# A change to a kernel

A Trainium2 kernel in raw Bass. Each change is traced through the code before it is run; then its result is given, and at the end why.

## The inputs

From the reference program:

~~~python
kernel_name = 'mk_adaln_d1_jaxref_r8_9d657c'
~~~

The reference program's inputs, by name, type and shape:

~~~text
L0_attn_x: float32 [16, 256, 256]
L0_attn_wq_codes: float32 [256, 2048]
L0_attn_wq_scales: float32 [8, 2048]
L0_attn_bq: float32 [2048]
L0_attn_wk_codes: float32 [256, 2048]
L0_attn_wk_scales: float32 [8, 2048]
L0_attn_bk: float32 [2048]
L0_attn_wv_codes: float32 [256, 2048]
L0_attn_wv_scales: float32 [8, 2048]
L0_attn_bv: float32 [2048]
L0_attn_wo_codes: float32 [2048, 256]
L0_attn_wo_scales: float32 [64, 256]
L0_attn_bo: float32 [256]
L0_ffn_W_fc: float32 [1024, 256]
L0_ffn_W_proj: float32 [256, 1024]
L0_c: float32 [16, 256]
L0_wmod: float32 [256, 1536]
~~~

## The kernel

This version passes the check below. Parts that the changes do not touch are left out, as marked.

~~~python
from contextlib import ExitStack
import numpy as np
import concourse.bass as bass
from concourse import mybir
F32 = mybir.dt.float32
F32R = mybir.dt.float32r
BF16 = mybir.dt.bfloat16
ALU = mybir.AluOpType
ACT = mybir.ActivationFunctionType
AX = mybir.AxisListType
P = 128
SA, CA1, GA, SB, CB1, GB, GABO = range(7)
NMOD = 7
def build_adaln_block(nc, x, wq_codes, wq_scales, bq, wk_codes, wk_scales, bk, wv_codes, wv_scales, bv,
                      wo_codes, wo_scales, bo, w_fc, w_proj, c, wmod, out):
    B, S, D = x.shape
    FEAT = wq_codes.shape[1]
    HD = 128
    H = FEAT // HD
    HID = w_fc.shape[0]
    BLOCK = D // wq_scales.shape[0]
    GROUP = 64
    DC = D // P
    NB = 2
    PAIRS = B // NB
    T = NB * S
    TC = T // P
    QC = S // P
    HC = HID // P
    VG = 2
# ... lines 31 to 33 left out
    WB = 512
    NST = 3
    NFW = 3
    TP = 2 * HID * D // P // WB
    ctx = ExitStack()
    with ctx:
        base = (int(nc.sbuf_base) + 31) // 32 * 32
        top = [base]
        def at(name, shape, dt, offset):
            return nc.alloc_sbuf_tensor_at(name, shape, dt, offset=offset)
# ... lines 44 to 56 left out
        hT = [own(f"hT_{p}", [P, DC, T], F32R) for p in ("hi", "lo")]
        qT = [own(f"qT_{p}", [P, T], F32R) for p in ("hi", "lo")]
        kT = [own(f"kT_{p}", [P, T], F32R) for p in ("hi", "lo")]
        pT0 = top[0]
        pT = [[own(f"pT_{p}{s}", [P, T], F32R) for s in range(NB)] for p in ("hi", "lo")]
        prob = [own(f"prob{s}", [P, QC, S], F32) for s in range(NB)]
        oT = [own(f"oT_{p}", [P, T], F32R) for p in ("hi", "lo")]
# ... lines 64 to 70 stand in the diff
        sq = [own(f"sq{b}", [P, T], F32) for b in range(2)]
        sq_sum = own("sq_sum", [P, T], F32)
        fc_c = [own(f"fc_c{b}", [P, DC, P], F32R) for b in range(NFW)]
        pj_c = [own(f"pj_c{b}", [P, D], F32R) for b in range(NFW)]
# ... lines 75 to 84 left out
        mod_ln1 = own("mod_ln1", [P, NMOD * DC, NB], F32)
        mod_y = own("mod_y", [P, NMOD * DC, NB], F32)
# ... lines 87 to 93 left out
        after = [ffn0]
# ... lines 95 to 99 left out
        w_stage = [over(f"w_stage{b}", [P, WB], F32) for b in range(NST)]
        s_stage = [over(f"s_stage{b}", [P, WB], F32) for b in range(NST)]
# ... lines 102 to 114 left out
        wmod2 = [at(f"wmod2_{k}", [P, 6 * D - M1], F32, wmod_at + DC * M1 * 4 + k * (6 * D - M1) * 4)
                 for k in range(DC)]
        assert wmod_at + DC * 6 * D * 4 <= ffn_end
        c_t = at("c_t", [B, D], F32, pT0)
# ... lines 119 to 124 stand in the diff
        a_ps, b_ps = bank("a_ps"), bank("b_ps")
        s_ps = [bank(f"s_ps{s}") for s in range(NB)]
        t_ps = bank("t_ps")
        o_ps = bank("o_ps")
        fc_dram = nc.dram_tensor("fc_dram", (HC, P, DC * P), F32, kind="Internal").ap()
        pj_dram = nc.dram_tensor("pj_dram", (HC, P, D), F32, kind="Internal").ap()
# ... lines 131 to 136 stand in the diff
        mod_ps_ready = sem("mod_ps_ready"); mod2_ps_ready = sem("mod2_ps_ready"); mod_set = sem("mod_set")
        bq_set = sem("bq_set")
        t_bf = sem("t_bf"); t_dve = sem("t_dve"); t_sg = sem("t_sg"); t_abs = sem("t_abs"); t_q = sem("t_q")
        t_sc = sem("t_sc"); t_gt = sem("t_gt"); t_tr = sem("t_tr")
        t_ev = sem("t_ev"); t_out = sem("t_out")
        w_prod = sem("w_prod"); w_hi = sem("w_hi"); w_lo = sem("w_lo")
        q_ready = sem("q_ready"); k_ready = sem("k_ready"); v_ready = sem("v_ready")
# ... lines 144 to 147 left out
        pT_ready = sem("pT_ready"); pT_hi = sem("pT_hi"); pT_lo = sem("pT_lo")
        o_ready = sem("o_ready"); o_hi = sem("o_hi"); o_lo = sem("o_lo")
        wo_done = sem("wo_done")
        xin_loaded = sem("xin_loaded"); xres_loaded = sem("xres_loaded")
        ln_self = [sem(f"ln_self{k}") for k in range(3)]
        var_ready = [sem(f"var_ready{k}") for k in range(3)]
        rstd_ready = [sem(f"rstd_ready{k}") for k in range(3)]
# ... lines 155 to 160 stand in the diff
        yT_act = sem("yT_act"); yT_dve = sem("yT_dve"); ytr_ready = sem("ytr_ready"); x1_done = sem("x1_done")
        fc_in = [sem(f"fc_in{b}") for b in range(NFW)]
        pj_in = [sem(f"pj_in{b}") for b in range(NFW)]
        f1_ready = sem("f1_ready"); relu_done = sem("relu_done"); sq_done = sem("sq_done")
        r_hi = sem("r_hi"); r_lo = sem("r_lo"); h4_done = sem("h4_done"); sum_done = sem("sum_done")
        f2_done = sem("f2_done"); ms_ready = sem("ms_ready")
        zT_act = sem("zT_act"); zT_dve = sem("zT_dve"); ztr_ready = sem("ztr_ready")
        out_ready = sem("out_ready"); out_stored = sem("out_stored")
        x_pairs = x.rearrange("(p s) (c t) d -> p t (s c) d", s=NB, t=P)
        out_pairs = out.rearrange("(p s) (c t) d -> p t (s c) d", s=NB, t=P)
        def wait(eng, semaphore, value):
            if isinstance(value, int) and value <= 0:
                return
# ... lines 174 to 200 stand in the diff
            sp.dma_start(c_t[:, :], c).then_inc(c_in, 16)
            sp.dma_start(x_in[:, :, :], x_pairs[0]).then_inc(xin_loaded, 16)
# ... lines 203 to 229 stand in the diff
            for k in range(DC):
# ... lines 231 to 237 stand in the diff
                        sp.wait_ge(mod2_ps_ready, 1)
                    else:
                        sp.wait_ge(t_bf, k - 1)
                    sp.dma_start(tern[k % 2][:, :].rearrange("p (r n) -> p r n", r=2),
                                 tern_source(k)).then_inc(tern_in, 16)
                k = h - 3
                if 0 <= k < TP:
                    sp.wait_ge(t_ev, k + 1)
                    dst, n = (fc_dram, k) if k < TP // 2 else (pj_dram, k - TP // 2)
                    sp.dma_start(dst[2 * n:2 * n + 2].rearrange("c p n -> p c n"),
                                 ternT[:, :].rearrange("p (c n) -> p c n", c=2)).then_inc(t_out, 16)
            def load_x_res(p):
                sp.dma_start(x_res[:, :, :], x_pairs[p]).then_inc(xres_loaded, 16)
            def load_x_in(p):
# ... lines 252 to 266 stand in the diff
                sp.wait_ge(out_stored, 16 * (p + 1))
            sp.wait_ge(w_lo, len(blocks))
            sp.wait_ge(t_tr, TP)
            sp.wait_ge(t_out, 16 * TP)
# ... lines 271 to 279 left out
        def _(pool):
# ... lines 281 to 283 left out
            pool.wait_ge(const_set, 3)
# ... lines 285 to 293 stand in the diff
                pool.tensor_tensor(rstd[k][:, :], veps[k][:, :], neg_half[:, :], ALU.pow).then_inc(rstd_ready[k], 1)
            def ternary(k):
# ... lines 296 to 298 left out
                pool.tensor_tensor(g, g, tsc[:, :].unsqueeze(2).to_broadcast([P, NG, GROUP]),
                                   ALU.mult).then_inc(t_q, 1)
# ... lines 301 to 309 stand in the diff
                    pool.wait_ge(inv_ready, NB * (N0 + h) + s + 1)
                    pool.tensor_tensor(prob[s][:, :, :], prob[s][:, :, :],
                                       row_inv[:, s, :].unsqueeze(2).to_broadcast([P, QC, S]),
                                       ALU.mult).then_inc(norm_done, 1)
            def ffn(p):
                for n in range(1, HC):
# ... lines 316 to 324 stand in the diff
                slot(0, h)
                if 0 <= h - 2 < TP:
# ... lines 327 to 335 stand in the diff
                        rstd_of(1, i + 1)
            for h in range(CUT, H):
# ... lines 338 to 351 stand in the diff
                wait(act, t_q, 2 * k)
                wait(act, t_gt, k)
                act.activation(tern_bf[:, :], tern[k % 2][:, :], ACT.Copy).then_inc(t_bf, 1)
                act.wait_ge(t_bf, k + 1)
# ... lines 356 to 369 stand in the diff
                act.activation(qT[0][:, :], a_ps[:, :], ACT.Identity,
                               bias=bqs[:, h % H:h % H + 1]).then_inc(q_hi, 1)
            def split_k(N0, h):
                act.wait_ge(k_ready, N0 + h + 1)
                act.activation(kT[0][:, :], b_ps[:, :], ACT.Identity,
                               bias=bks[:, h % H:h % H + 1]).then_inc(k_hi, 1)
# ... lines 376 to 380 left out
            def split_o(N0, h):
                act.wait_ge(o_ready, NB * (N0 + h) + 2)
                wait(act, wo_done, N0 + h)
                act.activation(oT[0][:, :], o_ps[:, :], ACT.Identity,
                               bias=bvs[:, h % H:h % H + 1]).then_inc(o_hi, 1)
# ... lines 386 to 389 left out
            def softmax_exp(N0, h, s):
                act.wait_ge(max_ready, NB * (N0 + h) + s + 1)
                wait(act, pT_ready, NB * (N0 + h - 1) + s + 1)
                for q in range(QC):
                    e = act.activation(prob[s][:, q, :], s_ps[s][:, q * S:(q + 1) * S], ACT.Exp,
                                       bias=neg_max[:, s, q:q + 1], accum_out=row_sum[:, s, q:q + 1])
                e.then_inc(exp_done, 1)
            def slot(N0, h, fill=True, first=None, second=None, gap=lambda n: None):
                if fill:
                    split_v(N0, h)
                if h >= 2:
                    split_o(N0, h - 2)
                if first:
                    first()
                if h >= 1:
                    split_p(N0, h - 1, 0)
                if fill:
                    softmax_exp(N0, h, 0)
                gap(0)
                if second:
                    second()
                gap(1)
                if h >= 1:
                    split_p(N0, h - 1, 1)
# ... lines 414 to 420 stand in the diff
                act.wait_ge(ln_lo[0], DC * ln1_count)
                for s in range(NB):
                    act.activation(vecT[:, 0, s * S:(s + 1) * S], y_ps[0][:, s * S:(s + 1) * S], ACT.Identity,
# ... lines 424 to 441 stand in the diff
                    act.activation(vecT[:, 0, s * S:(s + 1) * S], a_ps[:, s * S:(s + 1) * S], ACT.Copy,
                                   scale=mod_y[:, GB * DC, s:s + 1]).then_inc(zT_act, 1)
            for j in range(FIRST):
                split_weights(j)
            ln1_T(0)
            act.wait_ge(bq_set, 1)
# ... lines 448 to 464 stand in the diff
                        after_y(i, i + 2)
            N0 = H * (PAIRS - 1)
            for h in range(CUT, H + 1):
                slot(N0, h, fill=h < H)
                if h < H - 1:
                    split_q(N0, h + 1)
# ... lines 471 to 477 stand in the diff
            dve.wait_ge(cexp, 1)
            dve.tensor_scalar(c_e[:, :], c_e[:, :], 1.0, None, ALU.add).then_inc(csilu, 1)
            dve.wait_ge(csilu, 1)
            dve.reciprocal(c_s[:, :], c_e[:, :]).then_inc(csilu, 1)
            dve.wait_ge(csilu, 2)
# ... lines 483 to 489 stand in the diff
                dve.memset(wait_here[:, :], 0.0)
                for t in range(TC):
                    dve.bn_aggr(mv[k][:, t, :], stats[k][:, t, :]).then_inc(ln_self[k], 1)
                dve.wait_ge(ln_self[k], (2 * TC) * (p + 1))
                dve.tensor_scalar(veps[k][:, :], mv[k][:, :, 1], LN_EPS, None, ALU.add).then_inc(var_ready[k], 1)
            def ln_apply(k, p, tile, dst):
                dve.wait_ge(rstd_ready[k], p + 1)
                for t in range(TC):
                    e = dve.tensor_scalar(dst[:, t, :], tile[:, t, :], mv[k][:, t, 0:1], rstd[k][:, t:t + 1],
                                          ALU.subtract, ALU.mult)
# ... lines 500 to 512 stand in the diff
                return dve.tensor_copy(dst[:, :, :], mod[:, p, :, :])
# ... lines 514 to 555 left out
            def ternary(k):
# ... lines 557 to 570 left out
                dve.tensor_tensor(tg, tg, tcut[:, :].unsqueeze(2).to_broadcast([P, NG, GROUP]),
                                  ALU.is_gt).then_inc(t_gt, 1)
            def ternary_out(k):
# ... lines 574 to 587 stand in the diff
                                      ALU.subtract).then_inc(ln_lo[k], 1)
            def split_q(N0, h):
                dve.wait_ge(q_hi, N0 + h + 1)
                dve.scalar_tensor_tensor(qT[1][:, :], a_ps[:, :], bqs[:, h % H:h % H + 1], qT[0][:, :].bitcast(F32),
                                         ALU.add, ALU.subtract).then_inc(q_lo, 1)
# ... lines 593 to 609 left out
            def row_max(N0, h, s):
                dve.wait_ge(scores_ready, NB * (N0 + h) + s + 1)
                wait(dve, exp_done, NB * (N0 + h - 1) + s + 1)
                dve.tensor_reduce(neg_max[:, s, :], s_ps[s][:, :].rearrange("p (q k) -> p q k", q=QC), AX.X,
                                  ALU.max, negate=True).then_inc(max_ready, 1)
            def row_inverse(N0, h, s):
# ... lines 616 to 622 stand in the diff
                    if h >= 2:
                        split_o(N0, h - 2)
                    first()
                if fill:
                    row_max(N0, h, 0)
                if h >= 2 and not first:
                    split_o(N0, h - 2)
                if h >= 1:
                    split_p(N0, h - 1, 0)
                if second:
# ... lines 633 to 638 stand in the diff
                gap(0)
                if fill:
                    row_inverse(N0, h, 1)
                gap(1)
                if proj:
                    split_q(N0, h + 1)
                gap(2)
                if proj:
                    split_k(N0, h + 1)
                gap(3)
# ... lines 649 to 657 left out
            def residual(p):
                dve.wait_ge(ytr_ready, p + 1)
                dve.wait_ge(xres_loaded, 16 * (p + 1))
# ... lines 661 to 679 stand in the diff
                dve.wait_ge(sum_done, (HC - 1) * (p + 1))
                for s in range(NB):
# ... lines 682 to 687 stand in the diff
            def finish(p):
                dve.wait_ge(ztr_ready, p + 1)
                dve.wait_ge(rstd_ready[2], p + 1)
                for t in range(TC):
# ... lines 692 to 701 stand in the diff
            dve.wait_ge(bq_set, 1)
            split_q(0, 0)
            split_k(0, 0)
# ... lines 705 to 722 stand in the diff
                        ln_apply(0, i + 1, x_in, x_in)
                    if h == H:
                        set_mod_y(i)
# ... lines 726 to 731 stand in the diff
                slot(N0, h, fill=h < H, proj=h < H - 1)
            split_o(N0, H - 1)
# ... lines 734 to 742 stand in the diff
            PARTS = ((0, 0), (0, 1), (1, 0))
# ... lines 744 to 842 left out
            def out_proj(N0, h, p):
# ... lines 844 to 847 left out
                for d in range(DC):
                    for n, (a, b) in enumerate(PARTS):
                        mm = pe.matmul(y_ps[d][:, :], wo[a][:, h % H, d * P:(d + 1) * P], oT[b][:, :],
# ... lines 851 to 865 stand in the diff
                    q_proj(N0, h + 1)
                if h >= 1:
                    transpose_p(N0, h - 1, 1)
# ... lines 869 to 874 stand in the diff
                    k_proj(N0, h + 1)
                    p_times_v(N0, h - 1, 1)
                    v_proj(N0, h + 1)
                    return
                if free_b:
                    free_b()
                if proj:
                    k_proj(N0, h + 1)
                if h >= 1:
                    p_times_v(N0, h - 1, 0)
                if proj:
                    v_proj(N0, h + 1)
# ... lines 887 to 892 stand in the diff
                        pe.wait_ge(sq_done, HC * p + n - 1)
                    for d in range(DC):
                        for b in range(2):
                            mm = pe.matmul(s_ps[n % 2][:, :], fc_c[n % NFW][:, d, :], h2T[b][:, d, :],
                                           start=d == 0 and b == 0, stop=d == DC - 1 and b == 1)
                    mm.then_inc(f1_ready, 1)
                def second(n):
                    pe.wait_ge(pj_in[n % NFW], 16 * (loads(n % NFW) * p + n // NFW + 1))
                    pe.wait_ge(r_lo, HC * p + n + 1)
                    for d in range(DC):
                        for b in range(2):
                            mm = pe.matmul((a_ps, b_ps)[d][:, :], pj_c[n % NFW][:, d * P:(d + 1) * P],
# ... lines 905 to 925 stand in the diff
                                   start=True, stop=True)
                mm.then_inc(ms_ready, 1)
# ... lines 928 to 931 left out
            def z_back(p):
                pe.wait_ge(zT_act, NB * (p + 1))
                pe.wait_ge(zT_dve, p + 1)
# ... lines 935 to 943 stand in the diff
            for h in range(CUT):
                if h >= 1:
                    pe.wait_ge(w_lo, jobs[h - 1][-1] + 1)
                k = h - 3
                if h == 1:
                    slot(0, h, 0, early=second_modulation, free_b=lambda: pe.wait_ge(mod_set, 2))
# ... lines 950 to 954 left out
            with pe.Fori(0, PAIRS - 1) as i:
                for h in range(CUT, H + CUT):
                    N0 = H * i
                    if h == H - 1:
                        def before():
                            pe.wait_ge(v_lo, N0 + h + 1)
                            pe.wait_ge(k_lo, N0 + h + 1)
# ... lines 962 to 994 stand in the diff
                slot(N0, h, p, fill=h < H, proj=h < H - 1)
            out_proj(N0, H - 1, p)
# ... lines 997 to 1004 stand in the diff
        "L0_attn_wo_codes", "L0_attn_wo_scales", "L0_attn_bo", "L0_ffn_W_fc", "L0_ffn_W_proj", "L0_c", "L0_wmod"]
# ... lines 1006 to 1021 left out
~~~

## The check

Each version is built for the chip and then run in the instruction-level simulator with its race detector on. The run must end, and the outputs must be finite and agree with the reference within bounds. A version can fail by a data race, a semaphore race, a deadlock, NaN or inf, wrong values, a read of memory that it has not written, or a refusal by the build. The simulator fills memory that was never written with NaN and refuses most reads of bytes that still belong to an earlier tile.

## Change 1, to the kernel above

~~~diff
--- before.py
+++ after.py
@@ -64,7 +64,7 @@
         xin_at = room(TC * D * 4)
         x_in = at("x_in", [P, TC, D], F32, xin_at)
         vecT = at("vecT", [P, DC, T], F32, xin_at)
-        relu = [at(f"relu{b}", [P, T], F32, xin_at + b * T * 4) for b in range(2)]
+        h4 = [at(f"h4_{b}", [P, T], F32, xin_at + b * T * 4) for b in range(2)]
         ffn0 = top[0]
         x_res = own("x_res", [P, TC, D], F32)
         h2T = [own(f"h2T_{p}", [P, DC, T], F32R) for p in ("hi", "lo")]
@@ -119,6 +119,11 @@
         c_e = at("c_e", [B, D], F32, pT0 + D * 4)
         c_s = at("c_s", [B, D], F32, pT0 + 2 * D * 4)
         cT = at("cT", [P, DC, B], F32, pT0 + 3 * D * 4)
+        first_at = pT0 + 4 * D * 4
+        W0_BYTES = VG * HD * 4
+        w_first = [at(f"w_first{j}", [P, VG * HD], F32, first_at + 2 * j * W0_BYTES) for j in range(3 * DC)]
+        s_first = [at(f"s_first{j}", [P, VG * HD], F32, first_at + (2 * j + 1) * W0_BYTES) for j in range(3 * DC)]
+        assert first_at + 2 * 3 * DC * W0_BYTES <= xin_at
         def bank(name):
             return ctx.enter_context(nc.psum_tensor(name, [P, 512], F32))
         y_ps = [bank(f"y_ps{d}") for d in range(DC)]
@@ -131,6 +136,7 @@
         def sem(name):
             return ctx.enter_context(nc.semaphore(name))
         small_in = sem("small_in"); x0_in = sem("x0_in"); wmod1_in = sem("wmod1_in"); wmod2_in = sem("wmod2_in"); c_in = sem("c_in")
+        w_first_in = [sem(f"w_first_in{j}") for j in range(3 * DC)]; q_prod = sem("q_prod")
         tern_in = sem("tern_in"); w_in = [sem(f"w_in{b}") for b in range(NST)]
         const_set = sem("const_set"); ident_set = sem("ident_set")
         cexp = sem("cexp"); csilu = sem("csilu"); cT_ps_ready = sem("cT_ps_ready"); cT_ready = sem("cT_ready")
@@ -155,6 +161,7 @@
         xn_ready = [sem(f"xn_ready{k}") for k in range(2)]
         lnT_ready = [sem(f"lnT_ready{k}") for k in range(2)]
         ln_hi = [sem(f"ln_hi{k}") for k in range(2)]
+        ln_act = [sem(f"ln_act{k}") for k in range(2)]
         ln_f32 = [sem(f"ln_f32{k}") for k in range(2)]
         ln_lo = [sem(f"ln_lo{k}") for k in range(2)]
         modl_set = sem("modl_set"); mody_set = sem("mody_set")
@@ -174,27 +181,39 @@
             eng.wait_ge(semaphore, value)
         mats = {"q": (wq_codes, wq_scales, wq), "k": (wk_codes, wk_scales, wk), "v": (wv_codes, wv_scales, wv)}
         HB = WB // D
-        QB = FEAT // WB
-        blocks = [(m, d, 0) for m in "qkv" for d in range(DC)]
+        W0 = VG * HD
+        def blocks_of(c0, width):
+            return [(m, d, c0, width) for m in "qkv" for d in range(DC)]
+        def blocks_o(h0, h1):
+            return [("o", 0, h, WB) for h in range(h0, h1, HB)]
+        blocks = blocks_of(0, W0)
         FIRST = len(blocks)
-        for n in range(QB):
-            blocks += [("o", 0, h0) for h0 in range(n * H // QB, (n + 1) * H // QB, HB)]
-            if n + 1 < QB:
-                blocks += [(m, d, (n + 1) * WB) for m in "qkv" for d in range(DC)]
-        per_slot = [4, 2, 2, 2, 2, 2, 2, 3, 3, 2, 2]
+        blocks += blocks_of(W0, W0) + blocks_o(0, 2)
+        blocks += blocks_of(WB, WB) + blocks_o(2, 4)
+        blocks += blocks_of(2 * WB, WB)[0:3] + blocks_o(4, 6) + blocks_of(2 * WB, WB)[3:6] + blocks_o(6, 8)
+        blocks += blocks_of(3 * WB, WB)[0:3] + blocks_o(8, 10) + blocks_of(3 * WB, WB)[3:6] + blocks_o(10, 16)
+        per_slot = [6, 4, 4, 2, 2, 2, 2, 2, 3, 3, 2]
         assert len(per_slot) == CUT and FIRST + sum(per_slot) == len(blocks)
         jobs = [list(range(FIRST + sum(per_slot[:h]), FIRST + sum(per_slot[:h + 1]))) for h in range(CUT)]
+        dmas = [1 + HB if m == "o" else 2 for m, _, _, _ in blocks]
+        def part_of(job, n):
+            return job[n:n + 1] if n < 3 else job[3:]
+        def stage(j):
+            if j < FIRST:
+                return w_first[j], s_first[j], w_first_in[j], 16 * dmas[j]
+            b = (j - FIRST) % NST
+            return w_stage[b], s_stage[b], w_in[b], 16 * sum(dmas[FIRST + b:j + 1:NST])
         def tern_source(k):
             if k < TP // 2:
                 return w_fc.rearrange("(c p) n -> p c n", p=P)[:, 2 * k:2 * k + 2, :]
             k -= TP // 2
             return w_proj.rearrange("(r p) n -> p r n", p=P)[:, :, 2 * k * P:(2 * k + 2) * P]
-        def weight_tile(part, m, d, c0):
+        def weight_tile(part, m, d, c0, width):
             if m == "o":
                 return wo[part][:, c0:c0 + HB, :]
-            return mats[m][2][part][:, d, c0:c0 + WB]
-        def staged(t, m):
-            return t[:, :].rearrange("p (h n) -> p h n", n=D) if m == "o" else t[:, :]
+            return mats[m][2][part][:, d, c0:c0 + width]
+        def staged(t, m, width):
+            return t[:, :].rearrange("p (h n) -> p h n", n=D) if m == "o" else t[:, 0:width]
         block = ctx.enter_context(nc.Block())
         @block.sync
         def _(sp):
@@ -203,27 +222,26 @@
             for k in range(DC):
                 sp.dma_start(wmod1[k][:, :], wmod[k * P:(k + 1) * P, 0:M1]).then_inc(wmod1_in, 16)
             def load_block(j):
-                m, d, c0 = blocks[j]
-                b = j % NST
-                if j >= NST:
+                m, d, c0, width = blocks[j]
+                w_tile, s_tile, loaded, _ = stage(j)
+                if j >= FIRST + NST:
                     sp.wait_ge(w_lo, j - NST + 1)
                 if m == "o":
-                    sp.dma_start(staged(w_stage[b], m),
-                                 wo_codes.rearrange("(h p) n -> p h n", p=P)[:, c0:c0 + HB, :]).then_inc(w_in[b], 16)
-                    for g in range(P // BLOCK):
-                        src = wo_scales.rearrange("(h g) n -> g h n", g=P // BLOCK)[g:g + 1, c0:c0 + HB, :]
-                        sp.dma_start(staged(s_stage[b], m)[g * BLOCK:(g + 1) * BLOCK],
-                                     src.to_broadcast([BLOCK, HB, D])).then_inc(w_in[b], 16)
+                    sp.dma_start(staged(w_tile, m, width),
+                                 wo_codes.rearrange("(h p) n -> p h n", p=P)[:, c0:c0 + HB, :]).then_inc(loaded, 16)
+                    for h in range(HB):
+                        src = wo_scales.rearrange("(h g) n -> g h n", g=P // BLOCK)[:, c0 + h, :]
+                        sp.dma_start(s_tile[:, h * D:(h + 1) * D], src.unsqueeze(1).to_broadcast(
+                            [P // BLOCK, BLOCK, D])).then_inc(loaded, 16)
                 else:
                     codes, scales, _ = mats[m]
-                    sp.dma_start(w_stage[b][:, :], codes[d * P:(d + 1) * P, c0:c0 + WB]).then_inc(w_in[b], 16)
-                    for g in range(P // BLOCK):
-                        r = d * (P // BLOCK) + g
-                        sp.dma_start(s_stage[b][g * BLOCK:(g + 1) * BLOCK, :],
-                                     scales[r:r + 1, c0:c0 + WB].to_broadcast([BLOCK, WB])).then_inc(w_in[b], 16)
-            for j in range(FIRST):
+                    sp.dma_start(w_tile[:, 0:width], codes[d * P:(d + 1) * P, c0:c0 + width]).then_inc(loaded, 16)
+                    src = scales[d * (P // BLOCK):(d + 1) * (P // BLOCK), c0:c0 + width]
+                    sp.dma_start(s_tile[:, 0:width], src.unsqueeze(1).to_broadcast(
+                        [P // BLOCK, BLOCK, width])).then_inc(loaded, 16)
+            for j in range(FIRST + NST):
                 load_block(j)
-                if j == NST - 1:
+                if j == FIRST - 1:
                     for t, src in ((bqs, bq), (bks, bk), (bvs, bv), (bos, bo)):
                         with nc.allow_non_contiguous_dma("biases by head"):
                             sp.dma_start(t[:, :], src.rearrange("(h p) -> p h", p=P)).then_inc(small_in, 16)
@@ -231,7 +249,8 @@
                 sp.dma_start(wmod2[k][:, :], wmod[k * P:(k + 1) * P, M1:]).then_inc(wmod2_in, 16)
             for h in range(CUT):
                 for j in jobs[h]:
-                    load_block(j)
+                    if j >= FIRST + NST:
+                        load_block(j)
                 k = h - 1
                 if 0 <= k < TP:
                     if k < 2:
@@ -252,15 +271,23 @@
                 sp.wait_ge(ln_lo[0], DC * p)
                 sp.dma_start(x_in[:, :, :], x_pairs[p]).then_inc(xin_loaded, 16)
             def load_ffn(p):
-                for n in range(HC):
+                def load_fc(n):
                     b = n % NFW
                     if n >= NFW:
                         sp.wait_ge(f1_ready, HC * p + n - NFW + 1)
                     sp.dma_start(fc_c[b][:, :, :].bitcast(F32).rearrange("p d n -> p (d n)"),
                                  fc_dram[n]).then_inc(fc_in[b], 16)
+                def load_pj(n):
+                    b = n % NFW
                     if n >= NFW:
                         sp.wait_ge(f2_done, HC * p + n - NFW + 1)
                     sp.dma_start(pj_c[b][:, :].bitcast(F32), pj_dram[n]).then_inc(pj_in[b], 16)
+                load_fc(0)
+                load_fc(1)
+                for n in range(HC):
+                    if n + 2 < HC:
+                        load_fc(n + 2)
+                    load_pj(n)
             def store(p):
                 sp.wait_ge(out_ready, p + 1)
                 sp.dma_start(out_pairs[p], x_res[:, :, :]).then_inc(out_stored, 16)
@@ -285,9 +312,10 @@
             pool.affine_select(out=ident[:, :], in_=ident[:, :], compare_op=ALU.not_equal, fill=1.0, base=0,
                                pattern=[[-1, P]], channel_multiplier=1).then_inc(ident_set, 1)
             def product(j):
-                m, d, c0 = blocks[j]
-                pool.wait_ge(w_in[j % NST], 16 * (1 + P // BLOCK) * (j // NST + 1))
-                pool.tensor_tensor(w_stage[j % NST][:, :], w_stage[j % NST][:, :], s_stage[j % NST][:, :],
+                w_tile, s_tile, loaded, count = stage(j)
+                width = blocks[j][3]
+                pool.wait_ge(loaded, count)
+                pool.tensor_tensor(w_tile[:, 0:width], w_tile[:, 0:width], s_tile[:, 0:width],
                                    ALU.mult).then_inc(w_prod, 1)
             def rstd_of(k, count):
                 pool.wait_ge(var_ready[k], count)
@@ -301,9 +329,8 @@
                 pool.wait_ge(t_gt, k + 1)
                 pool.wait_ge(t_q, 2 * k + 1)
                 pool.tensor_tensor(tern_q[:, :], tern_q[:, :], tern_sg[:, :], ALU.mult).then_inc(t_q, 1)
-            product(0)
             rstd_of(0, 1)
-            for j in range(1, FIRST):
+            for j in range(DC, FIRST):
                 product(j)
             def slot(N0, h):
                 for s in range(NB):
@@ -316,9 +343,8 @@
                     pool.wait_ge(h4_done, HC * p + n + 1)
                     if n >= 2:
                         pool.wait_ge(sum_done, (HC - 1) * p + n - 1)
-                    pool.tensor_tensor(sq_sum[:, :], sq_sum[:, :], relu[n % 2][:, :],
+                    pool.tensor_tensor(sq_sum[:, :], sq_sum[:, :], h4[n % 2][:, :],
                                        ALU.add).then_inc(sum_done, 1)
-                rstd_of(2, p + 1)
             for h in range(CUT):
                 for j in jobs[h]:
                     product(j)
@@ -327,9 +353,11 @@
                     ternary(h - 2)
             with pool.Fori(0, PAIRS - 1) as i:
                 for h in range(CUT, H + CUT):
-                    if h == H + 4:
+                    if h == H + 6:
                         ffn(i)
                     slot(H * i, h)
+                    if h == H + 6:
+                        rstd_of(2, i + 1)
                     if h == 12:
                         rstd_of(0, i + 2)
                     if h == H + 2:
@@ -338,14 +366,18 @@
                 slot(H * (PAIRS - 1), h)
             rstd_of(1, PAIRS)
             ffn(PAIRS - 1)
+            rstd_of(2, PAIRS)
         @block.scalar
         def _(act):
             act.wait_ge(c_in, 16)
             act.activation(c_e[:, :], c_t[:, :], ACT.Exp, scale=-1.0).then_inc(cexp, 1)
             def split_weights(j):
-                m, d, c0 = blocks[j]
-                act.wait_ge(w_prod, j + 1)
-                act.activation(weight_tile(0, m, d, c0), staged(w_stage[j % NST], m), ACT.Copy,
+                m, d, c0, width = blocks[j]
+                if j < DC:
+                    act.wait_ge(q_prod, j + 1)
+                else:
+                    act.wait_ge(w_prod, j - DC + 1)
+                act.activation(weight_tile(0, m, d, c0, width), staged(stage(j)[0], m, width), ACT.Copy,
                                scale=HD ** -0.5 if m == "q" else 1.0).then_inc(w_hi, 1)
             def ternary(k):
                 act.wait_ge(tern_in, 16 * (k + 1))
@@ -356,14 +388,22 @@
                 act.activation(tern_sg[:, :], tern_bf[:, :], ACT.Sign).then_inc(t_sg, 1)
                 wait(act, t_tr, k)
                 act.activation(tern_q[:, :], tern_bf[:, :], ACT.Abs).then_inc(t_abs, 1)
-            def ln_T(k, p, dst):
-                for d in range(DC):
-                    act.wait_ge(ln_f32[k], DC * p + d + 1)
-                    act.activation(dst[0][:, d, :], vecT[:, d, :], ACT.Copy).then_inc(ln_hi[k], 1)
+            def ln_T(k, p, mod_tile, mod_ready, scale_row, bias_row, dst):
+                act.wait_ge(lnT_ready[k], p + 1)
+                act.wait_ge(mod_ready, p + 1)
+                for s in range(NB):
+                    e = act.activation(vecT[:, 0, s * S:(s + 1) * S], a_ps[:, s * S:(s + 1) * S], ACT.Identity,
+                                       scale=mod_tile[:, scale_row * DC, s:s + 1],
+                                       bias=mod_tile[:, bias_row * DC, s:s + 1])
+                e.then_inc(ln_act[k], 1)
+                act.wait_ge(ln_act[k], p + 1)
+                act.activation(dst[0][:, 0, :], vecT[:, 0, :], ACT.Copy).then_inc(ln_hi[k], 1)
+                act.wait_ge(ln_f32[k], p + 1)
+                act.activation(dst[0][:, 1, :], vecT[:, 1, :], ACT.Copy).then_inc(ln_hi[k], 1)
             def ln1_T(p):
                 wait(act, v_ready, H * p)
                 wait(act, k_ready, H * p)
-                ln_T(0, p, hT)
+                ln_T(0, p, mod_ln1, modl_set, CA1, SA, hT)
             def split_q(N0, h):
                 act.wait_ge(q_ready, N0 + h + 1)
                 wait(act, scores_ready, NB * (N0 + h))
@@ -414,7 +454,6 @@
                 gap(2)
                 if fill:
                     softmax_exp(N0, h, 1)
-                gap(3)
             def after_y(p, ln1_count):
                 act.wait_ge(wo_done, H * (p + 1))
                 act.wait_ge(mody_set, p + 1)
@@ -424,18 +463,24 @@
                                    scale=mod_y[:, GA * DC, s:s + 1],
                                    bias=mod_y[:, GABO * DC, s:s + 1]).then_inc(yT_act, 1)
             def ffn(p):
+                def relu(n):
+                    act.wait_ge(f1_ready, HC * p + n + 1)
+                    if n >= 2:
+                        act.wait_ge(r_lo, HC * p + n - 1)
+                        act.wait_ge(h4_done, HC * p + n - 1)
+                    act.activation(sq[n % 2][:, :], s_ps[n % 2][:, :], ACT.Relu).then_inc(relu_done, 1)
+                act.wait_ge(ln_lo[1], DC * (p + 1))
+                relu(0)
                 for n in range(HC):
-                    act.wait_ge(f1_ready, HC * p + n + 1)
-                    if n < 2:
-                        act.wait_ge(ln_lo[1], DC * (p + 1))
-                    elif n >= 3:
-                        act.wait_ge(sum_done, (HC - 1) * p + n - 2)
-                    act.activation(relu[n % 2][:, :], s_ps[n % 2][:, :], ACT.Relu).then_inc(relu_done, 1)
+                    if n + 1 < HC:
+                        relu(n + 1)
                     act.wait_ge(sq_done, HC * p + n + 1)
                     if n >= 2:
                         act.wait_ge(f2_done, HC * p + n - 1)
                     act.activation(pT[0][n % 2][:, :], sq[n % 2][:, :], ACT.Copy).then_inc(r_hi, 1)
-                    act.activation((relu[n % 2] if n else sq_sum)[:, :], sq[n % 2][:, :], ACT.Square).then_inc(h4_done, 1)
+                    if n >= 3:
+                        act.wait_ge(sum_done, (HC - 1) * p + n - 2)
+                    act.activation((h4[n % 2] if n else sq_sum)[:, :], sq[n % 2][:, :], ACT.Square).then_inc(h4_done, 1)
                 act.wait_ge(f2_done, HC * (p + 1))
                 act.wait_ge(sum_done, (HC - 1) * (p + 1))
                 for s in range(NB):
@@ -448,17 +493,19 @@
             split_q(0, 0)
             split_k(0, 0)
             for h in range(CUT):
-                slot(0, h, gap=lambda n: [split_weights(j) for j in jobs[h][n:n + 1]])
+                slot(0, h, gap=lambda n: [split_weights(j) for j in part_of(jobs[h], n)])
                 split_q(0, h + 1)
                 split_k(0, h + 1)
+                for j in part_of(jobs[h], 3):
+                    split_weights(j)
                 if 0 <= h - 2 < TP:
                     ternary(h - 2)
             with act.Fori(0, PAIRS - 1) as i:
                 for h in range(CUT, H + CUT):
                     slot(H * i, h,
-                         first=(lambda: ffn(i)) if h == H + 4 else None,
+                         first=(lambda: ffn(i)) if h == H + 6 else None,
                          second=(lambda: ln1_T(i + 1)) if h == H - 1 else
-                         (lambda: ln_T(1, i, h2T)) if h == H + 3 else None)
+                         (lambda: ln_T(1, i, mod_y, mody_set, CB1, SB, h2T)) if h == H + 4 else None)
                     split_q(H * i, h + 1)
                     split_k(H * i, h + 1)
                     if h == H + 1:
@@ -471,7 +518,7 @@
                     split_k(N0, h + 1)
             split_o(N0, H - 1)
             after_y(PAIRS - 1, PAIRS)
-            ln_T(1, PAIRS - 1, h2T)
+            ln_T(1, PAIRS - 1, mod_y, mody_set, CB1, SB, h2T)
             ffn(PAIRS - 1)
         @block.vector
         def _(dve):
@@ -483,7 +530,7 @@
             dve.tensor_tensor(c_s[:, :], c_s[:, :], c_t[:, :], ALU.mult).then_inc(csilu, 1)
             dve.wait_ge(cT_ps_ready, 1)
             dve.tensor_copy(cT[:, :, :], t_ps[:, 0:DC * B].rearrange("p (d b) -> p d b", d=DC)).then_inc(cT_ready, 1)
-            def ln_stats(k, p, tile, reader):
+            def ln_stats(k, p, tile):
                 for t in range(TC):
                     dve.bn_stats(stats[k][:, t, :], tile[:, t, :]).then_inc(ln_self[k], 1)
                 dve.wait_ge(ln_self[k], (2 * TC) * p + TC)
@@ -500,13 +547,18 @@
                 e.then_inc(xn_ready[k], 1)
             def ln1_stats(p):
                 dve.wait_ge(xin_loaded, 16 * (p + 1))
-                ln_stats(0, p, x_in, None)
+                ln_stats(0, p, x_in)
             ln1_stats(0)
+            for j in range(DC):
+                w_tile, s_tile, loaded, count = stage(j)
+                dve.wait_ge(loaded, count)
+                dve.tensor_tensor(w_tile[:, :], w_tile[:, :], s_tile[:, :], ALU.mult).then_inc(q_prod, 1)
             def split_weights(j):
-                m, d, c0 = blocks[j]
+                m, d, c0, width = blocks[j]
                 dve.wait_ge(w_hi, j + 1)
-                dve.scalar_tensor_tensor(weight_tile(1, m, d, c0), staged(w_stage[j % NST], m),
-                                         HD ** -0.5 if m == "q" else 1.0, weight_tile(0, m, d, c0).bitcast(F32),
+                dve.scalar_tensor_tensor(weight_tile(1, m, d, c0, width), staged(stage(j)[0], m, width),
+                                         HD ** -0.5 if m == "q" else 1.0,
+                                         weight_tile(0, m, d, c0, width).bitcast(F32),
                                          ALU.mult, ALU.subtract).then_inc(w_lo, 1)
             modv = mod[:, :, :, :].rearrange("p q (k d) s -> p q k d s", d=DC)
             def copy_mod(dst, p):
@@ -574,14 +626,15 @@
                 dve.wait_ge(t_tr, k + 1)
                 wait(dve, t_out, 16 * k)
                 dve.tensor_copy(ternT[:, :], b_ps[:, :]).then_inc(t_ev, 1)
-            def ln_T(k, p, mod_tile, scale_row, bias_row, dst):
+            def ln_T_f32(k, p, mod_tile, scale_row, bias_row):
+                dve.wait_ge(modl_set if k == 0 else mody_set, p + 1)
                 dve.wait_ge(lnT_ready[k], p + 1)
-                for d in range(DC):
-                    for s in range(NB):
-                        e = dve.tensor_scalar(vecT[:, d, s * S:(s + 1) * S], (a_ps, b_ps)[d][:, s * S:(s + 1) * S],
-                                              mod_tile[:, scale_row * DC + d, s:s + 1],
-                                              mod_tile[:, bias_row * DC + d, s:s + 1], ALU.mult, ALU.add)
-                    e.then_inc(ln_f32[k], 1)
+                for s in range(NB):
+                    e = dve.tensor_scalar(vecT[:, 1, s * S:(s + 1) * S], b_ps[:, s * S:(s + 1) * S],
+                                          mod_tile[:, scale_row * DC + 1, s:s + 1],
+                                          mod_tile[:, bias_row * DC + 1, s:s + 1], ALU.mult, ALU.add)
+                e.then_inc(ln_f32[k], 1)
+            def ln_T_lo(k, p, dst):
                 for d in range(DC):
                     dve.wait_ge(ln_hi[k], DC * p + d + 1)
                     dve.tensor_tensor(dst[1][:, d, :], vecT[:, d, :], dst[0][:, d, :].bitcast(F32),
@@ -616,7 +669,7 @@
                 dve.wait_ge(exp_done, NB * (N0 + h) + s + 1)
                 wait(dve, norm_done, NB * (N0 + h - 1) + s + 1)
                 dve.reciprocal(row_inv[:, s, :], row_sum[:, s, :]).then_inc(inv_ready, 1)
-            def slot(N0, h, fill=True, proj=True, first=None, second=None, gap=lambda n: None):
+            def slot(N0, h, fill=True, proj=True, first=None, second=None, third=None, gap=lambda n: None):
                 if fill:
                     split_v(N0, h)
                 if first:
@@ -633,6 +686,9 @@
                     second()
                 if fill:
                     row_max(N0, h, 1)
+                if third:
+                    third()
+                if fill:
                     row_inverse(N0, h, 0)
                 if h >= 1:
                     split_p(N0, h - 1, 1)
@@ -661,19 +717,23 @@
                 for n, ps in enumerate((a_ps, b_ps)):
                     xr = x_res[:, 2 * n:2 * n + 2, :].rearrange("p t d -> p (t d)")
                     dve.tensor_tensor(xr, ps[:, :], xr, ALU.add).then_inc(x1_done, 1)
+            def ln2_stats(p):
                 dve.wait_ge(x1_done, 2 * (p + 1))
-                ln_stats(1, p, x_res, None)
+                ln_stats(1, p, x_res)
             def set_mod_y(p):
                 copy_mod(mod_y, p).then_inc(mody_set, 1)
             def ffn(p):
+                def square(n):
+                    dve.wait_ge(relu_done, HC * p + n + 1)
+                    dve.scalar_tensor_tensor(sq[n % 2][:, :], s_ps[n % 2][:, :], 0.0, sq[n % 2][:, :],
+                                             ALU.max, ALU.mult).then_inc(sq_done, 1)
+                square(0)
                 for n in range(HC):
-                    dve.wait_ge(relu_done, HC * p + n + 1)
+                    if n + 1 < HC:
+                        square(n + 1)
+                    dve.wait_ge(r_hi, HC * p + n + 1)
                     if n >= 2:
-                        dve.wait_ge(h4_done, HC * p + n - 1)
-                        dve.wait_ge(r_lo, HC * p + n - 1)
-                    dve.scalar_tensor_tensor(sq[n % 2][:, :], s_ps[n % 2][:, :], 0.0, relu[n % 2][:, :],
-                                             ALU.max, ALU.mult).then_inc(sq_done, 1)
-                    dve.wait_ge(r_hi, HC * p + n + 1)
+                        dve.wait_ge(f2_done, HC * p + n - 1)
                     dve.tensor_tensor(pT[1][n % 2][:, :], sq[n % 2][:, :], pT[0][n % 2][:, :].bitcast(F32),
                                       ALU.subtract).then_inc(r_lo, 1)
                 dve.wait_ge(f2_done, HC * (p + 1))
@@ -682,6 +742,7 @@
                     e = dve.tensor_scalar(vecT[:, 1, s * S:(s + 1) * S], b_ps[:, s * S:(s + 1) * S],
                                           mod_y[:, GB * DC + 1, s:s + 1], None, ALU.mult)
                 e.then_inc(zT_dve, 1)
+            def mean_square(p):
                 dve.wait_ge(ms_ready, p + 1)
                 dve.tensor_scalar(veps[2][:, :], o_ps[:, 0:2 * TC:2], 1.0 / HID, RMS_EPS,
                                   ALU.mult, ALU.add).then_inc(var_ready[2], 1)
@@ -692,10 +753,11 @@
                     e = dve.scalar_tensor_tensor(x_res[:, t, :], (a_ps, b_ps)[t // 2][:, (t % 2) * D:(t % 2 + 1) * D],
                                                  rstd[2][:, t:t + 1], x_res[:, t, :], ALU.mult, ALU.add)
                 e.then_inc(out_ready, 1)
-            for j in range(4):
+            for j in range(DC):
                 split_weights(j)
-            ln_T(0, 0, mod_ln1, CA1, SA, hT)
-            for j in range(4, FIRST):
+            ln_T_f32(0, 0, mod_ln1, CA1, SA)
+            ln_T_lo(0, 0, hT)
+            for j in range(DC, FIRST):
                 split_weights(j)
             dve.wait_ge(small_in, 64)
             dve.tensor_scalar(bqs[:, :], bqs[:, :], HD ** -0.5, None, ALU.mult).then_inc(bq_set, 1)
@@ -705,18 +767,21 @@
             for h in range(CUT):
                 slot(0, h, first=(lambda: ternary_out(h - 3)) if 0 <= h - 3 < TP else None,
                      second=second_modulation if h == 1 else None,
-                     gap=lambda n: [split_weights(j) for j in jobs[h][n:n + 1]])
+                     gap=lambda n: [split_weights(j) for j in part_of(jobs[h], n)])
                 if 0 <= h - 2 < TP:
                     ternary(h - 2)
             with dve.Fori(0, PAIRS - 1) as i:
                 for h in range(CUT, H + CUT):
-                    slot(H * i, h, first=(lambda: ffn(i)) if h == H + 4 else None,
-                         second={H - 1: lambda: ln_T(0, i + 1, mod_ln1, CA1, SA, hT),
+                    slot(H * i, h, first=(lambda: ffn(i)) if h == H + 6 else None,
+                         second={H - 1: lambda: ln_T_f32(0, i + 1, mod_ln1, CA1, SA),
                                  H + 2: lambda: residual(i),
-                                 H + 3: lambda: ln_T(1, i, mod_y, CB1, SB, h2T),
-                                 H + 4: lambda: finish(i)}.get(h))
+                                 H + 4: lambda: ln_T_f32(1, i, mod_y, CB1, SB),
+                                 H + 6: lambda: (mean_square(i), finish(i))}.get(h),
+                         third={H - 1: lambda: ln_T_lo(0, i + 1, hT),
+                                H + 4: lambda: ln_T_lo(1, i, h2T)}.get(h))
                     if h == 11:
-                        dve.wait_ge(ln_f32[0], DC * (i + 1))
+                        dve.wait_ge(ln_f32[0], i + 1)
+                        dve.wait_ge(ln_act[0], i + 1)
                         copy_mod(mod_ln1, i + 1).then_inc(modl_set, 1)
                         ln1_stats(i + 1)
                     if h == 13:
@@ -726,6 +791,8 @@
                     if h == H + 1:
                         after_y(i, i + 2)
                     if h == H + 2:
+                        ln2_stats(i)
+                    if h == H + 3:
                         ln_apply(1, i, x_res, x_in)
             N0 = H * (PAIRS - 1)
             for h in range(CUT, H + 1):
@@ -734,9 +801,12 @@
             set_mod_y(PAIRS - 1)
             after_y(PAIRS - 1, PAIRS)
             residual(PAIRS - 1)
+            ln2_stats(PAIRS - 1)
             ln_apply(1, PAIRS - 1, x_res, x_in)
-            ln_T(1, PAIRS - 1, mod_y, CB1, SB, h2T)
+            ln_T_f32(1, PAIRS - 1, mod_y, CB1, SB)
+            ln_T_lo(1, PAIRS - 1, h2T)
             ffn(PAIRS - 1)
+            mean_square(PAIRS - 1)
             finish(PAIRS - 1)
         @block.tensor
         def _(pe):
@@ -851,15 +921,15 @@
                                        start=h % H == 0 and n == 0, stop=h % H == H - 1 and n == 2)
                 mm.then_inc(wo_done, 1)
             def slot(N0, h, p, fill=True, proj=True, before=None, middle=None, early=None, free_b=None,
-                     scored=False):
+                     free_o=None, scored=False):
                 if fill and not scored:
                     scores(N0, h, 0)
-                if early:
-                    early()
                 if h >= 1:
                     transpose_p(N0, h - 1, 0)
                 if fill:
                     scores(N0, h, 1)
+                if early:
+                    early()
                 if before:
                     before()
                 if proj and before is None:
@@ -869,6 +939,8 @@
                 if h >= 2 and not scored:
                     out_proj(N0, h - 2, p)
                 if middle:
+                    if free_o:
+                        free_o()
                     p_times_v(N0, h - 1, 0)
                     middle()
                     q_proj(N0, h + 1)
@@ -887,6 +959,8 @@
                 if h >= 1:
                     p_times_v(N0, h - 1, 1)
             def ffn(p, N0=None, h=None):
+                def loads(b):
+                    return len(range(b, HC, NFW))
                 def first(n):
                     pe.wait_ge(fc_in[n % NFW], 16 * (loads(n % NFW) * p + n // NFW + 1))
                     if n >= 2:
@@ -905,21 +979,24 @@
                                            pT[b][n % 2][:, :], start=n == 0 and b == 0,
                                            stop=n == HC - 1 and b == 1)
                     mm.then_inc(f2_done, 1)
-                def loads(b):
-                    return len(range(b, HC, NFW))
                 pe.wait_ge(ln_lo[1], DC * (p + 1))
                 first(0)
                 first(1)
                 if h:
                     out_proj(N0, h - 2, p + 1)
-                for n in range(2, HC):
+                    pe.wait_ge(v_lo, N0 + h + 1)
+                    pe.wait_ge(k_lo, N0 + h + 1)
+                first(2)
+                for n in range(3, HC):
                     first(n)
-                    second(n - 2)
+                    second(n - 3)
+                second(HC - 3)
                 second(HC - 2)
                 if h:
                     pe.wait_ge(sq_done, HC * p + HC - 1)
                     scores(N0, h, 0)
                 second(HC - 1)
+            def square_sum(p):
                 pe.wait_ge(sum_done, (HC - 1) * (p + 1))
                 for t in range(TC):
                     mm = pe.matmul(o_ps[:, 2 * t:2 * t + 2], sq_sum[:, t * P:(t + 1) * P], ones[:, :],
@@ -935,9 +1012,9 @@
                 back_transpose(ztr_ready)
             ln_transpose(0, 0)
             pe.wait_ge(ln_lo[0], DC)
-            pe.wait_ge(w_lo, 2)
+            pe.wait_ge(w_lo, DC)
             q_proj(0, 0)
-            pe.wait_ge(w_lo, 4)
+            pe.wait_ge(w_lo, 2 * DC)
             k_proj(0, 0)
             pe.wait_ge(w_lo, FIRST)
             v_proj(0, 0)
@@ -962,33 +1039,33 @@
                             ln_transpose(0, i + 1)
                         def middle():
                             pe.wait_ge(ln_lo[0], DC * (i + 2))
-                    elif h in (H + 2, H + 3, H + 4):
+                    elif h in (H + 2, H + 4, H + 6):
                         def before():
+                            if h == H + 6:
+                                square_sum(i)
                             pe.wait_ge(v_lo, N0 + h + 1)
                             pe.wait_ge(k_lo, N0 + h + 1)
                             if h == H + 2:
                                 y_back(i)
-                            elif h == H + 3:
+                            elif h == H + 4:
                                 ln_transpose(1, i)
                             else:
                                 z_back(i)
                         def middle():
                             if h == H + 2:
                                 pe.wait_ge(x1_done, 2 * (i + 1))
-                            elif h == H + 3:
-                                pe.wait_ge(ln_f32[1], DC * (i + 1))
+                            elif h == H + 4:
+                                pe.wait_ge(ln_f32[1], i + 1)
+                                pe.wait_ge(ln_act[1], i + 1)
                             else:
                                 pe.wait_ge(out_ready, i + 1)
-                                pe.wait_ge(var_ready[2], i + 1)
                     else:
                         before = middle = None
-                    if h == H + 4:
-                        pe.wait_ge(v_lo, N0 + h + 1)
-                        pe.wait_ge(k_lo, N0 + h + 1)
+                    if h == H + 6:
                         pe.wait_ge(exp_done, NB * (N0 + h))
-                        pe.wait_ge(o_lo, N0 + h - 1)
                         ffn(i, N0, h)
-                    slot(N0, h, i if h < H + 2 else i + 1, before=before, middle=middle, scored=h == H + 4)
+                    slot(N0, h, i if h < H + 2 else i + 1, before=before, middle=middle, scored=h == H + 6,
+                         free_o=(lambda: pe.wait_ge(var_ready[2], i + 1)) if h == H + 6 else None)
             p = PAIRS - 1
             N0 = H * p
             for h in range(CUT, H + 1):
@@ -997,8 +1074,10 @@
             y_back(p)
             pe.wait_ge(x1_done, 2 * (p + 1))
             ln_transpose(1, p)
-            pe.wait_ge(ln_f32[1], DC * (p + 1))
+            pe.wait_ge(ln_f32[1], p + 1)
+            pe.wait_ge(ln_act[1], p + 1)
             ffn(p)
+            square_sum(p)
             z_back(p)
 _INS = ["L0_attn_x", "L0_attn_wq_codes", "L0_attn_wq_scales", "L0_attn_bq", "L0_attn_wk_codes",
         "L0_attn_wk_scales", "L0_attn_bk", "L0_attn_wv_codes", "L0_attn_wv_scales", "L0_attn_bv",
~~~

### Trace

1. The diff, hunk by hunk.
 - `relu` becomes `h4` at `xin_at` (the bytes of `vecT`).
 - `w_first`/`s_first` are laid over `pT`, `prob` and `oT`. New semaphores are `w_first_in`, `q_prod`, `ln_act`.
 - Weight blocks gain a width and a new order; `per_slot`, `part_of`, `stage` and the scale DMAs change.
 - SP: `load_block`, and `load_ffn` with `fc` two ahead.
 - Pool: products start at `DC`; `ffn` moves to slot H+6; `rstd_of(2, ...)` leaves `ffn` and follows the slot.
 - ACT: `ln_T` does half 0 from `a_ps`; `ffn` runs `relu` one ahead.
 - DVE: first two products, `ln_T_f32`/`ln_T_lo`, a `third` hook, `ln2_stats`, and `mean_square` split from `ffn`.
 - PE: `early` later, `free_o`, `square_sum` split from `ffn`, new slots H+4 and H+6.

2. Space of `w_first`. `HB = WB // D` with `[P, DC, ...]` and a 512-column bank points to D = 256, T = 512, S = 256. pT takes 4 x 2048, prob 2 x 2048, oT 2 x 2048: 16384 bytes. The new use is 4 x 1024 + 12 x 1024 = 16384. The assert just holds.

3. Can `prob` be written while `w_first` is still needed? ACT's first exp follows scores(0,0). PE reaches those after `pe.wait_ge(w_lo, FIRST)` and `v_proj(0, 0)`. w_lo at 6 means every first block's product, hi and lo are done. That wait closes it.

4. Block counts. 6 first, then 7, 7, 8 and 10 make 32 more; `per_slot` sums 6+4+4+10+3+3+2 = 32. Heads 2 and 3 are in jobs[0], ready for slot 1. Heads 4 to 7 end in jobs[2], heads 8 to 11 in jobs[6], heads 12 to 15 in jobs[9]. Each is in time for slots 3, 7 and 11. The `wo` pair for heads 0 and 1 is in jobs[1], before out_proj(0) in slot 2.

5. Staging. Block 6 counts 16*2 on w_in[0], block 9 counts 64; block 12 is `o` with 3 DMAs, so 112, which `dmas` gives. SP loads j only at w_lo j-2, so each buffer is free. In slot 0 Pool's product(11) needs w_lo 9, reached in DVE gap(2), which needs no norm of slot 0. No cycle arises there.

6. `w_prod` and `q_prod`. ACT waits `w_prod, j - DC + 1` and Pool starts at j = DC, so j = 2 waits for 1. j = 0 and 1 use q_prod from DVE. The counts agree.

7. `ln_T`. ACT reads `a_ps` into vecT half 0 and DVE reads `b_ps` into half 1, on different banks. ACT's hi of half 1 waits `ln_f32[k], p + 1`; DVE's lo waits ln_hi. `mod_ln1` is overwritten only after ln_f32[0] and ln_act[0]. The first increment of modl_set stands in lines left out.

8. `ffn` by hand. ACT: relu(0), relu(1), hi(0), Square(0); relu(2) waits r_lo 1 and h4_done 1. DVE: square(0), square(1), lo(0), square(2). PE: first(0), first(1), out_proj, first(2) at sq_done 1, first(3), second(0). ACT's hi(2) waits f2_done 1, after first(3), which needs only square(1). SP's fc5 waits f1_ready 3 and pj3 waits f2_done 1, both reachable. In the last trips second(HC-3), second(HC-2) and second(HC-1) need pT writes that wait for earlier seconds only. h4[1] at n = 3 waits sum_done 1, Pool's add for n = 1. This loop runs to its end.

9. o_ps. The removed `o_lo` wait is replaced by the one out_proj(h-2) needs inside ffn. `square_sum` comes after that, and p_times_v(h-1, 0) waits `var_ready[2]` through free_o. That is sound provided `mean_square` runs.

10. Who raises `rstd_ready[2]` for slot H+6, and does `finish` sit behind it? Pool now runs, at h == H + 6: `ffn(i)`, `slot(H * i, h)`, then `rstd_of(2, i + 1)`. Pool's slot waits, for s = 0, `inv_ready, NB * (N0 + h) + s + 1`, that is the row_inverse(h, 0) of this same head.

11. DVE in the same slot: split_v, split_o, ffn, row_max(h, 0), split_p(h-1, 0), then `second()`, which is `(mean_square(i), finish(i))`; after it row_max(h, 1), `third`, and only then `row_inverse(N0, h, 0)`. With i = 0, N0 = 0 and h = H + 6 = 22 (H = 16), inv_ready stands at 44 when the slot begins. Pool asks for 45, and DVE gives the 45th only after `finish`.

12. `finish(0)` waits `dve.wait_ge(rstd_ready[2], p + 1)`, value 1. The only producer is the `pow` in rstd_of(2, 1), later in Pool's stream than the blocked wait. Could another source help? rstd_of(2, PAIRS) at the end is later still, and `row_inverse` is the only printed increment of inv_ready. Before the change rstd_of was the last line of Pool's `ffn`, ahead of the slot, so this ring did not exist.

13. Does the ring hold whatever the timing? The Trainium skill's architecture page says that each engine has its own instruction stream and synchronizes only through semaphores, so neither stream can pass its wait. PE also stops, since its slot waits `out_ready`. The loop has a trip whenever PAIRS is at least 2, as the loop and the tail imply.

14. Weighing. Steps 2 to 9 show no race, lost count or bad operand in the printed lines. Steps 10 to 13 show a certain ring in the first trip at slot H+6: DVE `finish` needs Pool's rstd, Pool's rstd needs its norm of head H+6, and that norm needs a DVE row_inverse placed after `finish`. The forecast is a deadlock.

Verdict before the run: it deadlocks (chance of passing: 3 in 100).

### Result

The version deadlocked.

~~~text
DeadlockException: Deadlock detected!
simulate(): machine quiescent with 10 timeline(s) still parked — deadlock:
  Core 0: PL waits for DVE, DVE waits for PL.
  The program has branches, so an instruction said to be still to come may never run.
  Core 0: PL is stuck at I-784 (TensorTensor, kernel.py:338): inv_ready (Sem151) is 44 and must be >= 45. DVE I-2774 (Reciprocal, kernel.py:671) adds 1 on each pass of its loop, and DVE is stuck in that loop at I-3290; 41 more instructions would add to it.
  Core 0: DVE is stuck at I-3290 (TensorScalarPtr, kernel.py:753): rstd_ready2 (Sem170) is 0 and must be >= 1. PL I-790 (TensorTensor, kernel.py:322) would add 1, but comes 3 instructions after I-784, where PL is stuck; 1 more instruction would add to it.
  Core 0: PE is stuck at I-5872 (EventSemaphore, just before kernel.py:860): out_ready (Sem207) is 0 and must be >= 1. DVE I-3293 (TensorScalarPtr, kernel.py:753) would add 1, but comes 3 instructions after I-3290, where DVE is stuck; 1 more instruction would add to it.
  Core 0: SP is stuck at I-6826 (FusedRegOps, just before kernel.py:293): out_ready (Sem207) is 0 and must be
~~~

## Trying a fix

Steps 10 to 12 found it: PL I-784 needs `inv_ready` 45, while DVE I-3290 in `finish` needs `rstd_ready2` 1, which PL I-790 raises only later. `rstd_of(2, i + 1)` must precede the Pool slot; this keeps `finish` where PE needs it. The tail's order holds.

~~~diff
--- before.py
+++ after.py
@@ -356,7 +356,6 @@
                     if h == H + 6:
                         ffn(i)
+                        rstd_of(2, i + 1)
                     slot(H * i, h)
-                    if h == H + 6:
-                        rstd_of(2, i + 1)
                     if h == 12:
                         rstd_of(0, i + 2)
~~~

Pool's `rstd_of(2, i + 1)` then waits only for `mean_square`, which needs `square_sum` and so Pool's finished `ffn`. DVE's preceding `split_p(N0, h - 1, 0)` needs the previous head's norm, already made. `finish` can therefore end and `row_inverse` follow. No count or address changes. The remaining risk is a fault in the second half of slot H+6, a later trip or the tail, none of which has run; the printed waits there look complete. Chance of passing: 88 in 100.

The patched version passed the check.

The pass confirms that the ring in slot H+6 is gone and that the second half of the slot, any later trips and the tail run; the patched version was not run on a chip. The patch cures the fault. It gives up Pool's norm of head H+6 ahead of `rstd_of`. Moving only `row_inverse(N0, h, 0)` ahead of `finish` would not do, since Pool's slot needs s = 1 too.

## Why change 1 failed

The rule: a wait must not stand ahead of an increment in its own stream on which the awaited increment depends. It comes from in-order streams. The Trainium skill's architecture page says that engines run their own streams and synchronize only through semaphores, so two streams that wait on each other's later instructions would hang a chip too; that is not run.

The trace in hindsight. The forecast was right. Steps 10 to 12 decided it, and the message confirms them. Step 13's PE wait on `out_ready` is also confirmed. Step 7 left the first `modl_set` increment to lines not printed, and step 2 inferred D, T and S; the patched version, which differs from the failing one only in this order, passes, so neither hides a fault that the check finds. The same pass bears out steps 5 and 8 on the staging counts and the `ffn` loop.

To carry over. When a producer is moved past other work in one engine's in-order stream, list the waits it now stands behind and follow each to its increment: if the engine that must raise it first waits for the moved producer, directly or through other engines, the streams deadlock.
